# A change to a kernel

A Trainium2 kernel in raw Bass. Each change is traced through the code before it is run; then its result is given, and at the end why.

## The inputs

From the reference program:

~~~python
kernel_name = 'mk_macaron_d2_jaxref_r8_fcd4b0'
~~~

The reference program's inputs, by name, type and shape:

~~~text
L0_attn_x: float32 [16, 256, 128]
L0_attn_Wq: float32 [256, 128]
L0_attn_bq: float32 [256]
L0_attn_Wk: float32 [256, 128]
L0_attn_bk: float32 [256]
L0_attn_Wv: float32 [128, 128]
L0_attn_bv: float32 [128]
L0_attn_Wo: float32 [128, 128]
L0_attn_bo: float32 [128]
L0_attn_head_norm_w: float32 [16, 8]
L0_attn_lq1: float32 [16, 8]
L0_attn_lk1: float32 [16, 8]
L0_attn_lq2: float32 [16, 8]
L0_attn_lk2: float32 [16, 8]
L0_ffn_router_w: float32 [8, 128]
L0_ffn_experts_bias: float32 [8]
L0_ffn_w1: float32 [8, 128, 256]
L0_ffn_w3: float32 [8, 128, 256]
L0_ffn_w2: float32 [8, 256, 128]
L0_ffn_sw1: float32 [1, 128, 256]
L0_ffn_sw3: float32 [1, 128, 256]
L0_ffn_sw2: float32 [1, 256, 128]
L1_attn_q_w: float32 [128, 128]
L1_attn_k_w: float32 [128, 128]
L1_attn_v_w: float32 [128, 128]
L1_attn_o_w: float32 [128, 128]
L1_attn_cs_w1: float32 [32, 128]
L1_attn_cs_b1: float32 [32]
L1_attn_cs_w2: float32 [16, 32]
L1_attn_cs_b2: float32 [16]
L1_attn_decay_params: float32 [16, 8]
L1_ffn_ln_gamma: float32 [128]
L1_ffn_ln_beta: float32 [128]
L1_ffn_fc1_q: int32 [128, 512]
L1_ffn_fc1_scales: float32 [1, 512]
L1_ffn_fc1_bias: float32 [512]
L1_ffn_fc2_q: int32 [512, 128]
L1_ffn_fc2_scales: float32 [4, 128]
L1_ffn_fc2_bias: float32 [128]
~~~

## The kernel

This version passes the check below. Parts that the changes do not touch are left out, as marked.

~~~python
from contextlib import ExitStack
import numpy as np
import concourse.bass as bass
from concourse import mybir
F32 = mybir.dt.float32
F32R = mybir.dt.float32r
F16 = mybir.dt.float16
BF16 = mybir.dt.bfloat16
I32 = mybir.dt.int32
ALU = mybir.AluOpType
ACT = mybir.ActivationFunctionType
AX = mybir.AxisListType
P = 128
# ... lines 14 to 16 left out
REGION = 4096 + 256
PAD = 16
SLOT = 256
SLOTS = 39
ROW = 2 * P + 4
NO_TOKEN = 1 << 20
LAMBDA_INIT = 0.8 - 0.6
# ... lines 24 to 31 left out
    def sem(self, name):
        sem = self.nc.alloc_semaphore(f"{self.prefix}_{name}")
        self.sems.append(sem)
        return sem
    def sb(self, name, shape, dt):
        return self.ctx.enter_context(self.nc.sbuf_tensor(f"{self.prefix}_{name}", shape, dt))
    def ps(self, name, shape, dt):
        return self.ctx.enter_context(self.nc.psum_tensor(f"{self.prefix}_{name}", shape, dt))
def wait_apart(engine, sem, value, made):
    if not isinstance(value, int):
        value = engine.compute_val(value)
        engine.wait_ge(made, 1)
    engine.wait_ge(sem, value)
class Steps:
    def __init__(self, engine, sem, per_round):
        self.engine, self.sem, self.per_round = engine, sem, per_round
    def begin(self, g):
        self.g, self.k = g, 0
    def __call__(self, instruction, apart=None):
        instruction.then_inc(self.sem, 1)
        self.k += 1
        value = self.g * self.per_round + self.k
        if apart is None:
            self.engine.wait_ge(self.sem, value)
        else:
            wait_apart(self.engine, self.sem, value, apart)
    def end(self):
        assert self.k == self.per_round, self.k
class ExpertWeights:
    def __init__(self, nc, ctx, w, tiles):
        self.w = w
        D, E = w["router_T"].shape
        NE, H = E + 1, w["w1"].shape[2]
        NC = H // P
        nm = Names(nc, ctx, "exp")
# ... lines 67 to 74 left out
        self.earlier = nm.sb("earlier", [P, P], F16)
# ... lines 76 to 84 left out
        self.before = nm.sb("before", [P, P], F32)
        self.consts_in = nm.sem("consts_in")
        rows = E * REGION + P * PAD + P
        pairs = 2 * P * tiles
        self.xs = nc.dram_tensor("exp_xs", [rows, ROW], F16, kind="Internal").ap()
# ... lines 90 to 102 left out
def sorted_moe(nc, tag, x, ident, neghalf, made, ew, first_layer, fetched_here, x_in=None, later=None):
# ... lines 104 to 108 left out
    NT = x.shape[1] - TG
    NG = NT // TG
    TB = 2 * TG
    BATCHES = [(0, 1), (1, 2)] + [(g, g + 2) for g in range(2, NG, 2)]
    NB = len(BATCHES)
# ... lines 114 to 126 left out
    with ExitStack() as ctx:
        nm = Names(nc, ctx, tag)
# ... lines 129 to 151 left out
        rows = nm.sb("rows", [P, 2, NT], I32)
# ... lines 153 to 232 left out
        x_added = nm.sem("x_added")
# ... lines 234 to 603 left out
        def _(pe):
# ... lines 605 to 646 left out
            def shared_down(g):
# ... lines 648 to 650 left out
                for t in range(TG):
                    n = 0
                    cols = slice(t * P, (t + 1) * P)
# ... lines 654 to 686 left out
            def expert_down(s):
# ... lines 688 to 691 left out
                for j in range(J):
                    n = 0
                    for c in range(NC):
                        cols = slice(c * SLOT + j * P, c * SLOT + (j + 1) * P)
# ... lines 696 to 735 left out
class LaterWeights:
    def __init__(self, nc, ctx, w):
        self.w = w
        F = w["fc1_q"].shape[1]
        NF, (D, CS) = w["wv_f"].shape[0], w["cs_w1T"].shape
        nm = Names(nc, ctx, "later")
# ... lines 742 to 745 left out
        self.cols = nm.sb("cols", [P, 2 + F // P], F32)
# ... lines 747 to 753 left out
        D, QKV = w["wqkv"].shape
        HD = w["rope_cos"].shape[2]
        self.wqkv = nm.sb("wqkv", [P, QKV], F32)
        self.qkv_bias = nm.sb("qkv_bias", [P, QKV], F32)
        self.diff_wo = nm.sb("diff_wo", [P, P], F32)
        self.wo_bias = nm.sb("wo_bias", [P, P], F32)
        self.head_w = nm.sb("head_w", [P, 1], F32)
        self.rope_cos = nm.sb("rope_cos", [P, 2, HD], F32)
        self.rope_sin = nm.sb("rope_sin", [P, 2, HD], F32)
# ... lines 763 to 792 left out
def dequantized_weights(nc, ctx, later):
    F = later.q1.shape[1]
    NC = F // P
    nm = Names(nc, ctx, "deq")
    q1, q2, s1, s2, cols, bias2 = later.q1, later.q2, later.s1, later.s2, later.cols, later.bias2
# ... lines 798 to 832 left out
def quantized_ffn(nc, tag, x, ident, neghalf, made, w, out_tiles=None, stored=None):
    NC = w["hi1"].shape[1] // P
    NG = x.shape[1] // TG - 1
    with ExitStack() as ctx:
        nm = Names(nc, ctx, tag)
# ... lines 838 to 883 left out
        def _(pool):
# ... lines 885 to 890 left out
            def add_bias(g):
                pool.wait_ge(x_kept, g + 1)
                xs = x[:, g * TG:(g + 1) * TG]
# ... lines 894 to 907 left out
        def _(a):
# ... lines 909 to 913 left out
            def silu(g, c):
# ... lines 915 to 917 left out
                nc.scalar.activation(y[:, g % 2, c], y_ps[:, c], ACT.Silu, bias=w["bias1"][:, c:c + 1]).then_inc(y_ready, 1)
            def keep_x(g):
                a.wait_ge(keep_ready, g + 1)
                a.wait_ge(hn_ready, g + 1)
                for t in range(TG):
                    xt = x[:, g * TG + t]
# ... lines 924 to 935 left out
        def _(dve):
# ... lines 937 to 969 left out
            def low(g):
                dve.wait_ge(hT_hi_ready, g + 1)
                nc.vector.tensor_tensor(hT_lo[:, g % 2], t_ps[:], hT_hi[:, g % 2].bitcast(F32), ALU.subtract).then_inc(hT_ready, 1)
            def add_z(g):
                dve.wait_ge(z_ready, g + 1)
                dve.wait_ge(x_biased, g + 1)
                xs = x[:, g * TG:(g + 1) * TG].rearrange("p t d -> p (t d)")
                nc.vector.scalar_tensor_tensor(xs, z_ps[:, g % 2], 0.25, xs, ALU.mult, ALU.add).then_inc(z_added, 1)
# ... lines 978 to 1002 left out
        def _(pe):
# ... lines 1004 to 1019 left out
            def down(g):
# ... lines 1021 to 1023 left out
                for t in range(TG):
                    cols = slice(t * P, (t + 1) * P)
                    for c in range(NC):
                        last = nc.tensor.matmul(z_ps[:, g % 2, cols], y[:, g % 2, c, cols], w["w2"][:, c], start=(c == 0), stop=(c == NC - 1))
# ... lines 1028 to 1037 left out
def diff_attention(nc, tag, x, ident, neghalf, made, later, ew):
    HEADS, HD = 16, 8
    MAPS = 2 * HEADS
    CH = MAPS // 4
    S = 2 * P
    NB = (x.shape[1] - TG) // 2
    STEPS = 24
    HALF = 12
    LAG = 4
# ... lines 1047 to 1053 stand in the diff
    with ExitStack() as ctx:
        nm = Names(nc, ctx, tag)
        qkv_bias, wo_bias, head_w, lam_in = later.qkv_bias, later.wo_bias, later.head_w, later.lam_in
        rope_cos, rope_sin = later.rope_cos, later.rope_sin
        wqkv_hi = nm.sb("wqkv_hi", [P, QKV], F32R)
        wqkv_lo = nm.sb("wqkv_lo", [P, QKV], F32R)
        wo = nm.sb("wo", [P, P], F32)
# ... lines 1061 to 1067 stand in the diff
        mv = nm.sb("mv", [P, 2, 2], F32)
        var = nm.sb("var", [P, 2], F32)
        rstd = nm.sb("rstd", [P, 2], F32)
# ... lines 1071 to 1077 stand in the diff
        by_sin = nm.sb("by_sin", [P, 2, 2 * MAPS, HD], F32)
        rot = nm.sb("rot", [P, 2, 2 * MAPS, HD], F32)
        q_pack = nm.sb("q_pack", [P, 2, 2, MAPS, PACK], F16)
        k_pack = nm.sb("k_pack", [P, 2, MAPS, PACK], F16)
        qT = nm.sb("qT", [P, 2, CH, S], F16)
        qmT = nm.sb("qmT", [P, 2, CH, S], F16)
        kT = nm.sb("kT", [P, CH, S], F16)
        k_one = nm.sb("k_one", [P, 2, 4, CH, S], F16)
# ... lines 1086 to 1092 stand in the diff
        rms = nm.sb("rms", [P, 2, HEADS], F32)
        on = nm.sb("on", [P, 2, HEADS, HD], F32)
        onT = nm.sb("onT", [P, S], F32)
# ... lines 1096 to 1098 left out
        m_ps = nm.ps("m_ps", [P, 2, 512], F32)
        m16 = [m_ps[:, i].bitcast(F16) for i in range(2)]
# ... lines 1101 to 1104 left out
        packs_ready = nm.sem("packs_ready")
        prepared = nm.sem("prepared")
# ... lines 1107 to 1110 left out
        d_own = nm.sem("d_own")
        var_ready = nm.sem("var_ready")
        rstd_ready = nm.sem("rstd_ready")
        xn_ready = nm.sem("xn_ready")
        xT_in_psum = nm.sem("xT_in_psum")
# ... lines 1116 to 1124 stand in the diff
        pack_lo_q = nm.sem("pack_lo_q")
        packT_in_psum = nm.sem("packT_in_psum")
        packT_ready = nm.sem("packT_ready")
# ... lines 1128 to 1130 left out
        qmT_in_psum = nm.sem("qmT_in_psum")
# ... lines 1132 to 1135 left out
        v_ready = nm.sem("v_ready")
# ... lines 1137 to 1139 left out
        o_weighted = nm.sem("o_weighted")
# ... lines 1141 to 1144 left out
        onT_ready = nm.sem("onT_ready")
        y_in_psum = nm.sem("y_in_psum")
        x_added = nm.sem("x_added")
# ... lines 1148 to 1151 left out
        def below(b, n):
            return isinstance(b, int) and b < n
        def unit(u):
            half, k = divmod(u, HALF)
# ... lines 1156 to 1159 left out
        def _(sp):
            sp.wait_ge(packs_ready, 6)
            def turn(A, B, C, D, par):
                if A is None:
                    return
                if below(A, 2) and A == 1:
                    sp.wait_ge(packs_ready, 7)
                for half in range(2):
                    wait_apart(sp, packT_ready, A * 4 + (4 if half else 1), made)
                    if C is not None:
                        wait_apart(sp, st_ready, C * STEPS + HALF * (half + 1), made)
                    for r in range(4):
                        rows, ch = slice(32 * r, 32 * r + 32), slice(4 * half, 4 * half + 4)
                        sp.dma_start(k_one[rows, par, r, ch], kT[rows, ch]).then_inc(k_one_ready[half], 16)
                if ew and A + 2 < NB:
# ... lines 1175 to 1178 left out
            for half in range(2):
                sp.wait_ge(k_one_ready[half], NB * 64)
        @block.gpsimd
        def _(pool):
# ... lines 1183 to 1185 left out
            def rms_of(b, half, j):
                if j == 0:
# ... lines 1188 to 1193 stand in the diff
            pool.wait_ge(packs_ready, 4)
            nc.gpsimd.memset(v[:, :, :, :, HD:HD + 1].rearrange("p a b c d -> p (a b c) d"), 1.0).then_inc(packs_ready, 1)
            nc.gpsimd.memset(k_pack[:, :, :, 3 * HD:3 * HD + 1].rearrange("p a b c -> p (a b) c"), 1.0).then_inc(packs_ready, 1)
            def turn(A, B, C, D, par):
                for u in range(STEPS):
                    if C is not None:
                        key, m0, n = unit(u)
                        wait_apart(pool, exp_ready, C * STEPS + u + 1, made)
                        pr = prob[:, u % RING].rearrange("p (m q) -> p m q", m=n)[:, :, 0:P]
# ... lines 1203 to 1210 stand in the diff
                                                               q_pack[:, par, j, :, 0:HD], ALU.subtract)
                            last.then_inc(pack_lo_q, 1)
                        if u == 21:
# ... lines 1214 to 1231 stand in the diff
                        rms_of(D, 1, u - 7)
            turns(pool, turn)
        @block.scalar
        def _(a):
            a.wait_ge(lam_summed, 1)
            nc.scalar.activation(lam_exp[:], lam_sum[:], ACT.Exp).then_inc(lam_exped, 1)
            def turn(A, B, C, D, par):
                for u in range(STEPS):
                    if D is not None and u == 3:
                        a.wait_ge(pv_done, (D + 1) * PAIRS)
                        a.wait_ge(o_in_psum, D * 2 + 1)
                        nc.scalar.activation(oT[:, 0], ot_ps[:, 0], ACT.Copy).then_inc(oT_copied, 1)
                    if C is not None:
                        a.wait_ge(st_ready, C * STEPS + u + 1)
                        if not (below(C, 1) and u < RING):
                            a.wait_ge(pv_done, C * PAIRS + (u - RING) // 2 + 1)
                        nc.scalar.activation(prob[:, u % RING], st_ps[:, u % 2], ACT.Exp, scale=SCALE).then_inc(exp_ready, 1)
                        if u == 1:
                            a.wait_ge(qmT_in_psum, C * 2 + 2)
                            nc.scalar.activation(qmT[:, par, :, 0:P], m16[1].rearrange("p (c q) -> p c q", q=P),
                                                 ACT.Copy).then_inc(qmT_ready, 1)
                        if u == 14:
                            a.wait_ge(pv_done, C * PAIRS + PAIRS // 2)
                            if not below(C, 1):
                                a.wait_ge(o_in_psum, C * 2)
                            nc.scalar.activation(oT[:, 0], ot_ps[:, 0], ACT.Copy).then_inc(oT_copied, 1)
                    if D is not None:
                        if u == 13:
# ... lines 1260 to 1285 stand in the diff
                                for half in range(2):
                                    a.wait_ge(k_one_ready[half], A * 64)
                            nc.scalar.activation(kT[:, 0:4], m16[0].rearrange("p (c q) -> p c q", q=S),
                                                 ACT.Copy).then_inc(packT_ready, 1)
                        if u in (20, 21):
                            j = u - 20
                            a.wait_ge(packT_in_psum, A * 4 + 2 + j)
                            nc.scalar.activation(qT[:, par, :, j * P:(j + 1) * P], m16[1 - j].rearrange("p (c q) -> p c q", q=P),
                                                 ACT.Copy).then_inc(packT_ready, 1)
                    if B is not None and u == 22:
                        a.wait_ge(qmT_in_psum, B * 2 + 1)
                        nc.scalar.activation(qmT[:, 1 - par, :, P:], m16[1].rearrange("p (c q) -> p c q", q=P),
                                             ACT.Copy).then_inc(qmT_ready, 1)
                    if A is not None and u == 23:
                        a.wait_ge(packT_in_psum, A * 4 + 4)
                        nc.scalar.activation(kT[:, 4:8], m16[0].rearrange("p (c q) -> p c q", q=S),
                                             ACT.Copy).then_inc(packT_ready, 1)
            turns(a, turn)
        @block.vector
        def _(dve):
# ... lines 1306 to 1312 stand in the diff
                    last = nc.vector.bn_stats(stats[:, j], x[:, b * 2 + j])
                a_step(last, made)
# ... lines 1315 to 1322 left out
            once(nc.vector.tensor_copy(wqkv_hi[:], later.wqkv[:]))
            nc.vector.tensor_reduce(lam_sum[:], lam_in[:, 0:2], op=ALU.add, axis=AX.X).then_inc(lam_summed, 1)
            nc.vector.tensor_tensor(wqkv_lo[:], later.wqkv[:], wqkv_hi[:].bitcast(F32), ALU.subtract)
# ... lines 1326 to 1336 stand in the diff
                if i == 0:
                    dve.wait_ge(fetched, A * 16)
                else:
                    dve.wait_ge(fetch_added, A * 4 - 2)
                for t in range(2):
                    n = A * 2 + 2 + t
                    nc.vector.scalar_tensor_tensor(x[:, n], yg[:, t, i], ew.gate[:, i, n:n + 1], x[:, n],
                                                   ALU.mult, ALU.add).then_inc(fetch_added, 1)
            def maxima(B, u, par):
                dve.wait_ge(s_ready, B * STEPS + u + 1)
                j, m0, n = (1, 2 * u, 2) if u < 16 else (0, 4 * (u - 16), 4)
                nc.vector.tensor_reduce(q_pack[:, par, j, m0:m0 + n, 3 * HD], s_ps[:, u % 2].rearrange("p (m k) -> p m k", m=n),
# ... lines 1349 to 1371 stand in the diff
                        dve.wait_ge(pv_done, (D + 1) * PAIRS if u == 3 else C * PAIRS + PAIRS // 2)
                        if u == 3:
                            dve.wait_ge(o_in_psum, D * 2 + 1)
                        elif not below(C, 1):
                            dve.wait_ge(o_in_psum, C * 2)
                        nc.vector.tensor_copy(oT[:, 1], ot_ps[:, 1]).then_inc(oT_copied, 1)
# ... lines 1378 to 1385 stand in the diff
                        if u == 20:
                            statistics(A + 1)
                        if u == 0:
                            dve.wait_ge(rstd_ready, A + 1)
                            for j in range(2):
                                last = nc.vector.tensor_scalar(xn[:, j], x[:, A * 2 + j], mv[:, j, 0:1], rstd[:, j:j + 1],
                                                               ALU.subtract, ALU.mult)
                            last.then_inc(xn_ready, 1)
                        if u == 3:
                            dve.wait_ge(xT_hi_ready, A + 1)
# ... lines 1396 to 1425 stand in the diff
                                                               k_pack[:, j, :, 0:HD], ALU.subtract)
                            last.then_inc(pack_lo, 1)
                    if D is not None:
                        if u == 6:
                            weigh(D, 1)
                            combine(D, 1)
                            d_step.end()
                        if u == 10:
                            dve.wait_ge(rms_ready, D * 4 + 4)
                            nc.vector.tensor_tensor(on[:].rearrange("p j h d -> p (j h) d"), o[:].rearrange("p j h d -> p (j h) d"),
                                                    rms[:].rearrange("p j h -> p (j h)").unsqueeze(2).broadcast_to([P, 2 * HEADS, HD]),
                                                    ALU.mult).then_inc(on_ready, 1)
                        if u == 15:
                            dve.wait_ge(y_in_psum, D + 1)
# ... lines 1440 to 1454 stand in the diff
            def scores(B, u, par):
                if not (below(B, 1) and u < 2):
                    pe.wait_ge(max_ready, B * STEPS + u - 1)
                if u == 0:
                    pe.wait_ge(packT_ready, B * 4 + 3)
                    pe.wait_ge(k_one_ready[0], B * 64 + 64)
                if u == 8:
                    pe.wait_ge(k_one_ready[1], B * 64 + 64)
# ... lines 1463 to 1491 left out
            def values(b, pair, par):
                u = 2 * pair
                pe.wait_ge(prob_ready, b * STEPS + u + 2)
                if u == 0:
                    pe.wait_ge(v_ready, b + 1)
# ... lines 1497 to 1501 left out
                for part in ((1,) if key else (1, 0)):
                    for w in (u, u + 1):
                        _, m0, n = unit(w)
                        pr = prob[:, w % RING].rearrange("p (m q) -> p m q", m=n)
                        for i in range(n):
                            c, r = divmod((m0 + i) % 16, 4)
                            col = (c % 2) * S + part * P
                            src = pr[:, i, 0:P] if key else pr[:, i, part * P:(part + 1) * P]
                            last = nc.tensor.matmul(ot_ps[32 * r:32 * r + 32, c // 2, col:col + P],
                                                    v[:, par, key, (m0 + i) // 2], src,
                                                    start=bool(key) and c % 2 == 0, stop=not key, skip_group_check=True)
                last.then_inc(pv_done, 1)
            def turn(A, B, C, D, par):
                for u in range(STEPS):
                    if B is not None:
                        scores(B, u, 1 - par)
                    if C is not None:
                        if u == 0:
                            pe.wait_ge(max_ready, (C + 1) * STEPS)
                            pe.wait_ge(qmT_ready, C * 2 + 1)
                            for c in range(CH):
                                last = nc.tensor.transpose(m16[1][:, c * P:(c + 1) * P],
                                                           q_pack[:, par, 0, 4 * c:4 * c + 4].rearrange("p m e -> p (m e)"), ident_h[:])
                            last.then_inc(qmT_in_psum, 1)
                        scores_T(C, u, par)
                    if u % 2 == 0 and u >= LAG and C is not None:
# ... lines 1528 to 1534 stand in the diff
                        for j in range(2):
                            last = nc.tensor.transpose(m_ps[:, 0, j * P:(j + 1) * P], xn[:, j], ident[:])
                        last.then_inc(xT_in_psum, 1)
                    if (u == 5 and D is not None) or (u == 16 and C is not None):
                        b, half = (D, 1) if u == 5 else (C, 0)
                        pe.wait_ge(oT_copied, (b * 2 + half + 1) * 2)
                        if u == 5:
                            if A is not None:
                                pe.wait_ge(xT_ready, A + 1)
                            if C is not None:
                                pe.wait_ge(qmT_ready, C * 2 + 2)
                            pe.wait_ge(o_weighted, D * 2 + 1)
# ... lines 1547 to 1555 stand in the diff
                                                           oT[:, c // 2, (c % 2) * S + j * P:(c % 2) * S + (j + 1) * P], ident[:])
                        last.then_inc(o_in_psum, 1)
                    if u in (7, 10) and A is not None:
# ... lines 1559 to 1586 stand in the diff
                        if u == 18:
                            pe.wait_ge(pack_lo, A + 1)
                            if C is not None:
                                pe.wait_ge(o_weighted, C * 2 + 1)
                        else:
                            pe.wait_ge(packT_ready, A * 4 + 3)
                        for c in range(4):
                            for j in range(2):
                                last = nc.tensor.transpose(m16[0][:, c * S + j * P:c * S + (j + 1) * P],
                                                           k_pack[:, j, 4 * (h4 + c):4 * (h4 + c) + 4].rearrange("p m e -> p (m e)"), ident_h[:])
                        last.then_inc(packT_in_psum, 1)
                    if A is not None and u in (19, 20):
                        j = u - 19
                        pe.wait_ge(pack_lo_q, A + 1)
                        if j == 1:
                            pe.wait_ge(packT_ready, A * 4 + 1)
                        for c in range(CH):
                            last = nc.tensor.transpose(m16[1 - j][:, c * P:(c + 1) * P],
                                                       q_pack[:, par, j, 4 * c:4 * c + 4].rearrange("p m e -> p (m e)"), ident_h[:])
                        last.then_inc(packT_in_psum, 1)
                    if B is not None and u == 21:
                        pe.wait_ge(max_ready, B * STEPS + 16)
                        if A is not None:
                            pe.wait_ge(packT_ready, A * 4 + 2)
                        elif C is not None:
                            pe.wait_ge(o_weighted, C * 2 + 1)
                        for c in range(CH):
                            last = nc.tensor.transpose(m16[1][:, c * P:(c + 1) * P],
                                                       q_pack[:, 1 - par, 1, 4 * c:4 * c + 4].rearrange("p m e -> p (m e)"), ident_h[:])
                        last.then_inc(qmT_in_psum, 1)
            turns(pe, turn)
def linear_attention(nc, tag, x, ident, neghalf, made, later):
# ... lines 1619 to 1621 left out
    S = 2 * P
# ... lines 1623 to 1627 left out
    with ExitStack() as ctx:
        nm = Names(nc, ctx, tag)
        w_in, c_in, wo, cs2, b1, rows = later.lin_w, later.lin_c, later.lin_wo, later.lin_cs2, later.lin_b1, later.lin_rows
# ... lines 1631 to 1660 left out
        prepared = nm.sem("prepared")
# ... lines 1662 to 1681 left out
        v_ready = nm.sem("v_ready")
# ... lines 1683 to 1685 left out
        x_added = nm.sem("x_added")
# ... lines 1687 to 1720 left out
        def _(a):
            a.wait_ge(later.lin_in, later.LIN_LOADS)
            nc.scalar.activation(tbase[:], rows[:, 1:2], ACT.Tanh, scale=0.5).then_inc(base_ready, 1)
# ... lines 1724 to 1731 left out
            def high(g, b):
                a.wait_ge(xT_in_psum, g + 1)
                nc.scalar.activation(xT_hi[:, b], tkq_ps[:], ACT.Copy).then_inc(xT_hi_ready, 1)
# ... lines 1735 to 1737 left out
            def decay(g, b):
# ... lines 1739 to 1744 left out
                nc.scalar.activation(inside, th[:].rearrange("p (s t) -> p s t", t=S)[:, :, 1:], ACT.Identity,
                                     bias=lam_shift[:, 0:1], scale=lam_scale[:, 0:1]).then_inc(lam_raw, 1)
# ... lines 1747 to 1780 left out
        def _(dve):
            once = Steps(dve, once_own, 0)
# ... lines 1783 to 1838 left out
            def add_out(g, b):
                dve.wait_ge(y_used, (g + 1) * NF)
                xs = x[:, bass.ds(g * TG, TG)].rearrange("p t d -> p (t d)")
# ... lines 1842 to 1925 left out
def build(nc, phases, x_d, const, ins, out_d):
    T = x_d.shape[0] * x_d.shape[1] // P
    with ExitStack() as ctx:
        nm = Names(nc, ctx, "all")
# ... lines 1930 to 1933 left out
        made = nm.sem("made")
# ... lines 1935 to 2002 left out
    half = a["L0_attn_head_norm_w"].shape[1] // 2
    freq = (1.0 / np.float32(10000.0) ** (np.arange(half, dtype=np.float32) / np.float32(half))).astype(np.float32)
    angle = np.arange(2 * P, dtype=np.float32)[:, None] * freq[None]
    cos, sin = np.cos(angle), np.sin(angle)
# ... lines 2007 to 2038 left out
~~~

## The check

Each version is built for the chip and then run in the instruction-level simulator with its race detector on. The run must end, and the outputs must be finite and agree with the reference within bounds. A version can fail by a data race, a semaphore race, a deadlock, NaN or inf, wrong values, a read of memory that it has not written, or a refusal by the build. The simulator fills memory that was never written with NaN and refuses most reads of bytes that still belong to an earlier tile.

## Change 1, to the kernel above

~~~diff
--- before.py
+++ after.py
@@ -1047,7 +1047,9 @@
     RING = 6
     PAIRS = STEPS // 2
     QKV = 3 * MAPS * HD - MAPS * HD // 2
-    W2 = QKV // 2
+    QK = MAPS * HD
+    PARTS = ((0, QK), (QK, QKV))
+    LO = 32
     SCALE = HD ** -0.5
     PACK = 32
     RMS_EPS = 1e-6
@@ -1061,7 +1063,7 @@
         ident_bf = nm.sb("ident_bf", [P, P], BF16)
         ident_h = nm.sb("ident_h", [P, P], F16)
         mask = nm.sb("mask", [P, 4, P], BF16)
-        branch = nm.sb("branch", [P, HEADS, 2], F32)
+        branch = nm.sb("branch", [P, HEADS], F32)
         lam_sum = nm.sb("lam_sum", [P, 2, HEADS], F32)
         lam_exp = nm.sb("lam_exp", [P, 2, HEADS], F32)
         stats = nm.sb("stats", [P, 2, 6], F32)
@@ -1071,7 +1073,9 @@
         xn = nm.sb("xn", [P, 2, P], F32)
         xT_hi = nm.sb("xT_hi", [P, S], F32R)
         xT_lo = nm.sb("xT_lo", [P, S], F32R)
-        qk = nm.sb("qk", [P, 2, 2 * MAPS, HD], F32)
+        bias_rows = nm.sb("bias_rows", [2 * LO, QKV], F32R)
+        wo_rows = nm.sb("wo_rows", [2 * LO, P], F32R)
+        two_ones = nm.sb("two_ones", [2 * LO, P], F32R)
         v_new = nm.sb("v_new", [P, 2, HEADS, HD], F32)
         v = nm.sb("v", [P, 2, 2, HEADS, PACK], F32)
         by_cos = nm.sb("by_cos", [P, 2, 2 * MAPS, HD], F32)
@@ -1086,7 +1090,7 @@
         prob = nm.sb("prob", [P, RING, 512], F32)
         oT = nm.sb("oT", [P, 2, 512], F32)
         inv = nm.sb("inv", [P, 2, MAPS // 2], F32)
-        weighted = nm.sb("weighted", [P, 2, MAPS, HD], F32)
+        weighted = nm.sb("weighted", [P, 2, 2, HEADS // 2, 2, HD], F32)
         o = nm.sb("o", [P, 2, HEADS, HD], F32)
         osq = nm.sb("osq", [P, 2, HEADS, HD], F32)
         ms = nm.sb("ms", [P, 2, HEADS], F32)
@@ -1116,9 +1120,8 @@
         xT_hi_ready = nm.sem("xT_hi_ready")
         xT_ready = nm.sem("xT_ready")
         qkv_in_psum = nm.sem("qkv_in_psum")
-        qkv_ready = nm.sem("qkv_ready")
-        cos_ready = nm.sem("cos_ready")
-        sin_ready = nm.sem("sin_ready")
+        rope_taken = nm.sem("rope_taken")
+        v_taken = nm.sem("v_taken")
         rot_ready = nm.sem("rot_ready")
         pack_hi = nm.sem("pack_hi")
         pack_lo = nm.sem("pack_lo")
@@ -1188,6 +1191,12 @@
                     pool.wait_ge(ms_ready, b * 2 + half + 1)
                 heads = slice(8 * half, 8 * half + 8)
                 nc.gpsimd.tensor_tensor(rms[:, j, heads], ms[:, j, heads], neghalf[:, 0:8], ALU.pow).then_inc(rms_ready, 1)
+            def keep_v(b, par):
+                new = v_new[:].rearrange("p j h d -> p (j h) d")
+                to = v[:, par].rearrange("p j h w -> p (j h) w")
+                nc.gpsimd.tensor_copy(to[:, :, HD + 1:2 * HD + 1], new)
+                nc.gpsimd.tensor_tensor(v[:, par, :, :, 0:HD], v_new[:],
+                                        branch[:].unsqueeze(1).unsqueeze(3).broadcast_to([P, 2, HEADS, HD]), ALU.mult).then_inc(v_ready, 1)
             scale_of(0)
             nc.gpsimd.memset(v[:], 0.0).then_inc(packs_ready, 1)
             nc.gpsimd.memset(k_one[:, 0].bitcast(F32), 0.0).then_inc(packs_ready, 1)
@@ -1203,8 +1212,8 @@
                         nc.gpsimd.affine_select(out=pr, in_=pr, compare_op=ALU.is_ge, fill=0.0, base=0,
                                                 pattern=[[0, n], [1, P]], channel_multiplier=-1).then_inc(prob_ready, 1)
                     if A is not None:
-                        if u == 15:
-                            wait_apart(pool, pack_hi, A * 4 + 2, made)
+                        if u == 14:
+                            wait_apart(pool, pack_hi, A * 4 + 4, made)
                             nc.gpsimd.memset(q_pack[:, par, :, :, 3 * HD], 0.0)
                             for j in range(2):
                                 last = nc.gpsimd.tensor_tensor(q_pack[:, par, j, :, HD:2 * HD], rot[:, j, 0:MAPS],
@@ -1214,18 +1223,19 @@
                             scale_of(A + 1)
                         if u in (9, 12):
                             j = (u - 9) // 3
-                            pool.wait_ge(qkv_ready, A * 2 + j + 1)
-                            nc.gpsimd.tensor_tensor(by_cos[:, j], qk[:, j],
-                                                    rope_cos[:, j].unsqueeze(1).broadcast_to([P, 2 * MAPS, HD]),
-                                                    ALU.mult).then_inc(cos_ready, 1)
+                            pool.wait_ge(rope_taken, A * 2 + j + 1)
+                            if not below(A, 1):
+                                pool.wait_ge(pack_lo, A)
+                            nc.gpsimd.tensor_tensor(rot[:, j], by_cos[:, j], by_sin[:, j], ALU.add).then_inc(rot_ready, 1)
                     if below(A, 1) and u == STEPS - 1:
                         nc.gpsimd.memset(k_one[:, 1].bitcast(F32), 0.0).then_inc(packs_ready, 1)
                     if B is not None and u == 4:
                         if D is not None:
                             wait_apart(pool, pv_done, (D + 1) * PAIRS, made)
-                        wait_apart(pool, qkv_ready, B * 2 + 2, made)
-                        nc.gpsimd.tensor_copy(v[:, 1 - par, :, :, 0:HD].rearrange("p j h d -> p (j h) d"),
-                                              v_new[:].rearrange("p j h d -> p (j h) d")).then_inc(v_ready, 1)
+                        if below(B, 1):
+                            pool.wait_ge(prepared, 1)
+                        wait_apart(pool, v_taken, B * 2 + 2, made)
+                        keep_v(B, 1 - par)
                     if D is not None and u in (1, 2):
                         rms_of(D, 0, u - 1)
                     if D is not None and u in (7, 8):
@@ -1260,26 +1270,31 @@
                             a.wait_ge(onT_in_psum, D + 1)
                             nc.scalar.activation(onT[:], m_ps[:, 0, 0:S], ACT.Copy).then_inc(onT_ready, 1)
                     if A is not None:
-                        if u == 3:
+                        if u == 2:
                             a.wait_ge(xT_in_psum, A + 1)
                             nc.scalar.activation(xT_hi[:], m_ps[:, 0, 0:S], ACT.Copy).then_inc(xT_hi_ready, 1)
-                        if u == 14:
-                            a.wait_ge(rot_ready, A + 1)
-                            if below(A, 1):
-                                a.wait_ge(packs_ready, 6)
-                            if C is not None:
-                                a.wait_ge(qmT_in_psum, C * 2 + 2)
-                            for j in range(2):
-                                src = rot[:, j, 0:MAPS].unsqueeze(2).broadcast_to([P, MAPS, 2, HD])
-                                dst = q_pack[:, par, j].rearrange("p m (r d) -> p m r d", d=2 * HD)[:, :, :, 0:HD]
-                                nc.scalar.activation(dst, src, ACT.Copy).then_inc(pack_hi, 1)
-                        if u == 15:
-                            if not below(A, 1):
-                                a.wait_ge(packT_in_psum, A * 4)
-                            for j in range(2):
-                                src = rot[:, j, MAPS:].unsqueeze(2).broadcast_to([P, MAPS, 2, HD])
-                                dst = k_pack[:, j, :, 0:2 * HD].rearrange("p m (r d) -> p m r d", d=HD)
-                                nc.scalar.activation(dst, src, ACT.Copy).then_inc(pack_hi, 1)
+                        if u in (9, 11):
+                            j = (u - 9) // 2
+                            a.wait_ge(qkv_in_psum, A * 2 + j + 1)
+                            if B is not None:
+                                a.wait_ge(v_ready, B + 1)
+                            nc.scalar.activation(v_new[:, j].rearrange("p h d -> p (h d)"), m_ps[:, 1, QK:QKV - QK], ACT.Copy).then_inc(v_taken, 1)
+                        if u in (12, 13):
+                            j = u - 12
+                            a.wait_ge(rot_ready, A * 2 + j + 1)
+                            if j == 0:
+                                if below(A, 1):
+                                    a.wait_ge(packs_ready, 6)
+                                else:
+                                    a.wait_ge(packT_in_psum, A * 4)
+                                if C is not None:
+                                    a.wait_ge(qmT_in_psum, C * 2 + 2)
+                            src = rot[:, j, 0:MAPS].unsqueeze(2).broadcast_to([P, MAPS, 2, HD])
+                            dst = q_pack[:, par, j].rearrange("p m (r d) -> p m r d", d=2 * HD)[:, :, :, 0:HD]
+                            nc.scalar.activation(dst, src, ACT.Copy).then_inc(pack_hi, 1)
+                            src = rot[:, j, MAPS:].unsqueeze(2).broadcast_to([P, MAPS, 2, HD])
+                            dst = k_pack[:, j, :, 0:2 * HD].rearrange("p m (r d) -> p m r d", d=HD)
+                            nc.scalar.activation(dst, src, ACT.Copy).then_inc(pack_hi, 1)
                         if u == 19:
                             a.wait_ge(packT_in_psum, A * 4 + 1)
                             if not below(A, 1):
@@ -1306,7 +1321,7 @@
             once = Steps(dve, once_own, 0)
             once.begin(0)
             a_step = Steps(dve, a_own, 2)
-            d_step = Steps(dve, d_own, 10)
+            d_step = Steps(dve, d_own, 8)
             def statistics(b):
                 a_step.begin(b)
                 for j in range(2):
@@ -1326,11 +1341,16 @@
             nc.vector.tensor_scalar(wo[:], later.diff_wo[:], head_w[:, 0:1], 1.0 - LAMBDA_INIT, ALU.mult, ALU.mult)
             nc.vector.tensor_copy(ident_bf[:], ident[:])
             nc.vector.tensor_copy(ident_h[:], ident[:])
-            nc.vector.memset(branch[:, :, 0], 1.0)
+            once(nc.vector.memset(two_ones[:].bitcast(F32), 0.0))
+            nc.vector.memset(two_ones[0:1].bitcast(F32), 1.0)
+            nc.vector.memset(two_ones[LO:LO + 1].bitcast(F32), 1.0)
+            for rows, bias in ((bias_rows, qkv_bias), (wo_rows, wo_bias)):
+                once(nc.vector.tensor_copy(rows[:], bias[0:2 * LO]))
+                nc.vector.tensor_tensor(rows[LO:2 * LO], bias[LO:2 * LO], rows[LO:2 * LO].bitcast(F32), ALU.subtract)
             nc.vector.tensor_copy(mask[:], later.causal[:].unsqueeze(1).broadcast_to([P, 4, P]))
             dve.wait_ge(lam_exped, 1)
-            once(nc.vector.tensor_tensor(branch[:, :, 1], lam_exp[:, 1], lam_exp[:, 0], ALU.subtract))
-            nc.vector.tensor_scalar(branch[:, :, 1], branch[:, :, 1], -LAMBDA_INIT, None, ALU.add).then_inc(prepared, 1)
+            once(nc.vector.tensor_tensor(branch[:], lam_exp[:, 1], lam_exp[:, 0], ALU.subtract))
+            nc.vector.tensor_scalar(branch[:], branch[:], -LAMBDA_INIT, None, ALU.add).then_inc(prepared, 1)
             nc.vector.memset(q_pack[:].bitcast(F32), 0.0).then_inc(packs_ready, 1)
             nc.vector.memset(k_pack[:].bitcast(F32), 0.0).then_inc(packs_ready, 1)
             def add_fetched(A, i):
@@ -1349,23 +1369,36 @@
                                         op=ALU.max, axis=AX.X, negate=True).then_inc(max_ready, 1)
             def weigh(b, half):
                 d_step.begin(b)
-                d_step.k = 5 * half
+                d_step.k = 4 * half
                 dve.wait_ge(o_in_psum, b * 2 + half + 1)
-                om = m_ps[:].rearrange("p j (m d) -> p j m d", d=PACK)
-                d_step(nc.vector.reciprocal(inv[:], om[:, :, :, HD]))
-                br = branch[:, 8 * half:8 * half + 8].rearrange("p h r -> p (h r)").unsqueeze(1).broadcast_to([P, 2, 16])
-                d_step(nc.vector.tensor_tensor(inv[:], inv[:], br, ALU.mult))
-                nc.vector.tensor_tensor(weighted[:, :, 16 * half:16 * half + 16], om[:, :, :, 0:HD],
-                                        inv[:].unsqueeze(3).broadcast_to([P, 2, 16, HD]), ALU.mult).then_inc(o_weighted, 1)
+                d_step(nc.vector.reciprocal(inv[:], m_ps[:].rearrange("p j (m w) -> p j m w", w=PACK)[:, :, :, HD]))
+                cols = m_ps[:].rearrange("p j (h w) -> p (j h) w", w=2 * PACK)[:, :, HD + 1:2 * PACK - HD - 1]
+                om = cols.rearrange("p a (r c) -> p a r c", r=2)[:, :, :, 0:HD]
+                nc.vector.tensor_tensor(weighted[:, half].rearrange("p j h r d -> p (j h) r d"), om,
+                                        inv[:].rearrange("p j (h r) -> p (j h) r", r=2).unsqueeze(3).broadcast_to([P, HEADS, 2, HD]),
+                                        ALU.mult).then_inc(o_weighted, 1)
             def combine(b, half):
                 dve.wait_ge(o_weighted, b * 2 + half + 1)
                 heads = slice(8 * half, 8 * half + 8)
-                both = weighted[:, :, 16 * half:16 * half + 16].rearrange("p j (h r) d -> p j h r d", r=2)
+                both = weighted[:, half]
                 om, sq = o[:, :, heads], osq[:, :, heads]
                 d_step(nc.vector.tensor_tensor(om, both[:, :, :, 0], both[:, :, :, 1], ALU.add))
                 d_step(nc.vector.tensor_tensor(sq, om, om, ALU.mult))
                 d_step(nc.vector.tensor_reduce(ms[:, :, heads], sq, op=ALU.add, axis=AX.X))
                 nc.vector.tensor_scalar(ms[:, :, heads], ms[:, :, heads], 1.0 / HD, RMS_EPS, ALU.mult, ALU.add).then_inc(ms_ready, 1)
+            def rotate(A, j):
+                hf = HD // 2
+                if not below(A, 1):
+                    dve.wait_ge(rot_ready, A * 2)
+                dve.wait_ge(qkv_in_psum, A * 2 + j + 1)
+                qk = m_ps[:, :, 0:QK].rearrange("p b (m d) -> p b m d", d=HD)
+                cos = by_cos[:, j].rearrange("p (b m) d -> p b m d", b=2)
+                sin = by_sin[:, j].rearrange("p (b m) d -> p b m d", b=2)
+                nc.vector.tensor_tensor(cos, qk, rope_cos[:, j].unsqueeze(1).unsqueeze(1).broadcast_to([P, 2, MAPS, HD]), ALU.mult)
+                for lo, hi in ((0, hf), (hf, 0)):
+                    last = nc.vector.tensor_tensor(sin[:, :, :, lo:lo + hf], qk[:, :, :, hi:hi + hf],
+                                                   rope_sin[:, j, lo:lo + hf].unsqueeze(1).unsqueeze(1).broadcast_to([P, 2, MAPS, hf]), ALU.mult)
+                last.then_inc(rope_taken, 1)
             def turn(A, B, C, D, par):
                 for u in range(STEPS):
                     if (u == 3 and D is not None) or (u == 15 and C is not None):
@@ -1378,8 +1411,8 @@
                     if B is not None:
                         maxima(B, u, 1 - par)
                     if ew and A is not None:
-                        if u in (9, 14) and 1 <= A < NB - 1:
-                            add_fetched(A, (u - 9) // 5)
+                        if u in (12, 13) and 1 <= A < NB - 1:
+                            add_fetched(A, u - 12)
                         if u == 20 and 1 <= A < NB - 1:
                             dve.wait_ge(fetch_added, A * 4)
                     if A is not None:
@@ -1396,30 +1429,8 @@
                             nc.vector.tensor_tensor(xT_lo[:], m_ps[:, 0, 0:S], xT_hi[:].bitcast(F32),
                                                     ALU.subtract).then_inc(xT_ready, 1)
                         if u in (8, 11):
-                            j = (u - 8) // 3
-                            dve.wait_ge(qkv_in_psum, A * 2 + j + 1)
-                            if B is not None:
-                                dve.wait_ge(v_ready, B + 1)
-                            flat = qk[:, j].rearrange("p m d -> p (m d)")
-                            nc.vector.tensor_tensor(flat[:, 0:W2], m_ps[:, 0, 0:W2], qkv_bias[:, 0:W2], ALU.add)
-                            nc.vector.tensor_tensor(flat[:, W2:512], m_ps[:, 1, 0:512 - W2], qkv_bias[:, W2:512], ALU.add)
-                            nc.vector.tensor_tensor(v_new[:, j].rearrange("p h d -> p (h d)"), m_ps[:, 1, 512 - W2:W2],
-                                                    qkv_bias[:, 512:], ALU.add).then_inc(qkv_ready, 1)
-                        if u == 12:
-                            dve.wait_ge(qkv_ready, A * 2 + 2)
-                            hf = HD // 2
-                            for lo, hi in ((0, hf), (hf, 0)):
-                                last = nc.vector.tensor_tensor(by_sin[:, :, :, lo:lo + hf], qk[:, :, :, hi:hi + hf],
-                                                               rope_sin[:, :, lo:lo + hf].unsqueeze(2).broadcast_to([P, 2, 2 * MAPS, hf]),
-                                                               ALU.mult)
-                            last.then_inc(sin_ready, 1)
-                        if u == 13:
-                            dve.wait_ge(sin_ready, A + 1)
-                            dve.wait_ge(cos_ready, A * 2 + 2)
-                            flat = "p j m d -> p (j m d)"
-                            nc.vector.tensor_tensor(rot[:].rearrange(flat), by_cos[:].rearrange(flat), by_sin[:].rearrange(flat),
-                                                    ALU.add).then_inc(rot_ready, 1)
-                        if u == 16:
+                            rotate(A, (u - 8) // 3)
+                        if u == 15:
                             dve.wait_ge(pack_hi, A * 4 + 4)
                             for j in range(2):
                                 last = nc.vector.tensor_tensor(k_pack[:, j, :, 2 * HD:3 * HD], rot[:, j, MAPS:],
@@ -1440,15 +1451,12 @@
                             xs = x[:, bass.ds(D * 2, 2)]
                             nc.vector.tensor_tensor(xs, xs, m_ps[:, 1, 0:S].rearrange("p (j d) -> p j d", d=P),
                                                     ALU.add).then_inc(x_added, 1)
-                            dve.wait_ge(x_added, D * 2 + 1)
-                            nc.vector.tensor_tensor(xs, xs, wo_bias[:].unsqueeze(1).broadcast_to([P, 2, P]),
-                                                    ALU.add).then_inc(x_added, 1)
                     if C is not None and u == 17:
                         weigh(C, 0)
                     if C is not None and u == 18:
                         combine(C, 0)
             turns(dve, turn)
-            dve.wait_ge(x_added, 2 * NB)
+            dve.wait_ge(x_added, NB)
         @block.tensor
         def _(pe):
             pe.wait_ge(prepared, 1)
@@ -1528,7 +1536,7 @@
                         values(C, (u - LAG) // 2, par)
                     if u % 2 == 0 and u < LAG and D is not None:
                         values(D, (STEPS - LAG + u) // 2, 1 - par)
-                    if u == 2 and A is not None:
+                    if u == 1 and A is not None:
                         pe.wait_ge(xn_ready, A + 1)
                         if not below(A, 1):
                             pe.wait_ge(packT_ready, A * 4)
@@ -1547,9 +1555,10 @@
                         else:
                             if D is not None:
                                 pe.wait_ge(onT_ready, D + 1)
-                                pe.wait_ge(x_added, D * 2 + 1)
+                                pe.wait_ge(x_added, D + 1)
                             elif A is not None:
-                                pe.wait_ge(qkv_ready, A * 2 + 2)
+                                pe.wait_ge(rope_taken, A * 2 + 2)
+                                pe.wait_ge(v_taken, A * 2 + 2)
                         for j in range(2):
                             for c in range(4):
                                 last = nc.tensor.transpose(m_ps[:, j, c * P:(c + 1) * P],
@@ -1559,28 +1568,34 @@
                         j = (u - 7) // 3
                         pe.wait_ge(xT_ready, A + 1)
                         if j == 1:
-                            pe.wait_ge(qkv_ready, A * 2 + 1)
+                            pe.wait_ge(rope_taken, A * 2 + 1)
+                            pe.wait_ge(v_taken, A * 2 + 1)
                         else:
                             if C is not None:
                                 pe.wait_ge(qmT_ready, C * 2 + 2)
                             if D is not None:
                                 pe.wait_ge(o_weighted, D * 2 + 2)
-                        for part in range(2):
+                        for part, (lo, hi) in enumerate(PARTS):
+                            out = m_ps[:, part, 0:hi - lo]
+                            nc.tensor.matmul(out, two_ones[:], bias_rows[:, lo:hi], start=True, stop=False)
                             for i, (xt, wt) in enumerate(((xT_hi, wqkv_hi), (xT_hi, wqkv_lo), (xT_lo, wqkv_hi))):
-                                last = nc.tensor.matmul(m_ps[:, part, 0:W2], xt[:, j * P:(j + 1) * P],
-                                                        wt[:, part * W2:(part + 1) * W2], start=(i == 0), stop=(i == 2))
+                                last = nc.tensor.matmul(out, xt[:, j * P:(j + 1) * P], wt[:, lo:hi], start=False, stop=(i == 2))
                         last.then_inc(qkv_in_psum, 1)
                     if u == 12 and D is not None:
                         pe.wait_ge(on_ready, D + 1)
                         if A is not None:
-                            pe.wait_ge(qkv_ready, A * 2 + 2)
+                            pe.wait_ge(rope_taken, A * 2 + 2)
                         for j in range(2):
                             last = nc.tensor.transpose(m_ps[:, 0, j * P:(j + 1) * P], on[:, j].rearrange("p h d -> p (h d)"), ident[:])
                         last.then_inc(onT_in_psum, 1)
                     if u == 14 and D is not None:
                         pe.wait_ge(onT_ready, D + 1)
+                        if A is not None:
+                            pe.wait_ge(v_taken, A * 2 + 2)
                         for j in range(2):
-                            last = nc.tensor.matmul(m_ps[:, 1, j * P:(j + 1) * P], onT[:, j * P:(j + 1) * P], wo[:], start=True, stop=True)
+                            out = m_ps[:, 1, j * P:(j + 1) * P]
+                            nc.tensor.matmul(out, two_ones[:], wo_rows[:], start=True, stop=False)
+                            last = nc.tensor.matmul(out, onT[:, j * P:(j + 1) * P], wo[:], start=False, stop=True)
                         last.then_inc(y_in_psum, 1)
                     if A is not None and u in (18, 22):
                         h4 = 0 if u == 18 else 4
~~~

### Trace

1. Hunks in order.
- Constants: `W2` out; `QK`=256, `PARTS`=((0,256),(256,640)), `LO`=32; `QKV`=768-128=640.
- SBUF: `branch` [P,16]; `qk` out; new F32R `bias_rows` [64,640], `wo_rows` [64,128], `two_ones` [64,128]; `weighted` reshaped, same size.
- Semaphores: `qkv_ready`, `cos_ready`, `sin_ready` out; `rope_taken`, `v_taken` in.
- Pool: `keep_v` writes `v`; q low part at u=14; `rot` sum at u=9,12; new waits at u=4.
- ACT: `xT_hi` at u=2; `v_new` from `m_ps[:,1]` at u=9,11; packs at u=12,13.
- DVE: `d_step` 8; constants set up; `weigh`, `combine` rewritten; `rotate` at u=8,11; `add_fetched` at 12,13; k low part at 15; bias add out; `x_added` ends at `NB`.
- PE: xn transposes at u=1; new waits; bias matmuls open the qkv and wo groups.

2. Shapes. Part 0 fills columns 0:256 of bank 0, part 1 columns 0:384 of bank 1, both within 512. `qk = m_ps[:, :, 0:QK]` takes q from bank 0 and k from bank 1. `m_ps[:, 1, QK:QKV - QK]` is 256:384, 128 values, equal to `HEADS*HD`. The layout agrees.

3. Do two engines read one bank together? The bank indices rest on `m_ps` being [P,2,512] F32, one 2 KiB bank per index. First turn, A=0, j=0:
- PE u=7: matmuls into both banks, `last.then_inc(qkv_in_psum, 1)`, value 1.
- DVE u=8, `rotate(0,0)`: `dve.wait_ge(qkv_in_psum, A * 2 + j + 1)` = 1, then three `tensor_tensor` reading `m_ps[:, :, 0:QK]`, so bank 1 columns 0:256 on all 128 partitions.
- ACT u=9: `a.wait_ge(qkv_in_psum, A * 2 + j + 1)` = 1, `v_ready` only when B exists, then reads `m_ps[:, 1, QK:QKV - QK]`, bank 1 columns 256:384, all 128 partitions.

4. Is there any edge between these two readers? ACT does not wait on `rope_taken`; `rotate` waits on `rot_ready` and `qkv_in_psum`, not `v_taken`. `rot_ready` A*2 comes from the previous turn. In the first turn ACT's earlier instruction is the u=2 copy, and both readers are released by the same increment. In a middle turn ACT's Exp steps wait on `st_ready` and `pv_done` from PE; PE's first wait on `rope_taken` A*2+1 stands at u=10 after `scores_T(C, 10)`, so Exp u=9 and the copy behind it do not follow `rotate`. `v_ready` B+1 comes from pool u=4, earlier. For j=1 (PE u=10, DVE u=11, ACT u=11) PE first waits `rope_taken` A*2+2 at u=12; again no edge. Indirectly `maxima(B, 8)` precedes `rotate` on DVE, so `max_ready` for u=8 says nothing about it either. The Trainium skill, "PSUM — Partial Sum Buffer", states that a ScalarE read and a VectorE read of one bank and quadrant collide, even on disjoint columns, and that guarding must go by bank, not address. In the removed code DVE alone evacuated both banks. The two reads are unordered on bank 1 from the first turn.

5. `two_ones` and bias rows. The zero memset goes through `once`; the writes to partitions 0 and 32 start on quadrant boundaries. `once(tensor_copy(rows[:], ...))` precedes the subtract; both its SBUF inputs start at partition 32. Row 0 holds the rounded bias, row 32 the remainder, provided the bias is the same on every partition, as the old per-partition add needed. All 64 partitions are written, so no NaN enters the sum. `prepared` fires on a later DVE instruction and PE opens with `pe.wait_ge(prepared, 1)`. The memsets write an F32R tensor through an F32 view; the Trainium skill does not say whether the build accepts that as a float32r matmul operand.

6. PSUM groups. Each part starts with `start=True` on the bias matmul (K=64, M=128) in its own bank. At u=14 the j=0 group ends before j=1's start clears the bits of bank 1; the data stays. The group mixes an F32R and an F32 matmul, each with matching operands. No group loses its partial sum.

7. `keep_v` and `weigh`. `v` columns: 0:8 weighted by `branch`, 8 the ones, 9:17 plain. `cols` is 9:55 of a 64-wide head, 46 wide; r=0 gives 9:17 of map 0 (plain), r=1 starts at 32, columns 0:8 of map 1 (weighted). This equals the old weights 1 and -λ. `branch` is written before `prepared`; pool waits on it for B=0. The two pool writes have disjoint columns, both in one queue; `v_ready` rides on the second.

8. `v_new`. ACT writes for A after `v_ready` B+1; pool reads for B after `v_taken` B*2+2, two increments per turn. With B=A-1, pool u=4 needs 2A, reached in the previous turn. Closed both ways, no cycle.

9. `by_cos`, `by_sin`, `rot`. DVE rewrites after `rot_ready` A*2, both pool sums of A-1. Pool reads after `rope_taken` A*2+j+1. Pool overwrites `rot` after `pack_lo` A, which follows `pack_hi` 4A, so ACT's and DVE's reads are over. Pool's own read of `rot` at u=14 of the previous turn carries `pack_lo_q`, for which pool itself has no printed wait; later pool waits on `exp_ready` lead through PE's `pack_lo_q` wait at u=19 once C exists. For A=1, B=0: `rope_taken` 3 follows `qkv_in_psum` 3, issued by PE after its `pack_lo_q` 1 wait. Ordered.

10. Counts. `pack_hi`: two per j, four per turn; pool now waits 4A+4 since q packs are increments 1 and 3. `d_step`: 1 in `weigh` plus 3 in `combine` = 4 per half, 8 at `end()`. `x_added`: one per D; PE waits D+1, the tail `NB`. All agree.

11. Moved PE work. xn transposes at u=1 write bank 0 after `packT_ready` A*4, covering the u=23 `kT` copy; the previous `weigh(C,0)` is covered by the u=18 `o_weighted` wait. ACT reads bank 1 at u=1 and bank 0 at u=2, DVE bank 0 at u=3 after `xT_hi_ready`. PE u=12 writes bank 0 after `rope_taken` A*2+2; u=14 writes bank 1 after `v_taken` A*2+2 and, in queue order, the u=12 wait. u=16 with D follows those; without D it waits on both semaphores itself.

12. Wait cycles. ACT u=12,13 wait `rot_ready`, from pool u=9,12, which follow `exp_ready` for those u, already issued by ACT, and `rope_taken`. Pool u=14 waits on ACT u=13. DVE u=15 waits `pack_hi`, then copies `oT[:, 1]` first, on `pv_done`; PE's u=14 needs only `v_taken` and `onT_ready` from ACT u=11,13. `add_fetched` at 12,13 waits `fetched` and its own counter; the `fetched` increments are left out. No cycle appears.

13. Weighing. Shapes, counts and values close. One fault stands on printed lines: DVE's `rotate` and ACT's `v_new` copy read bank 1 of `m_ps` in the same quadrants, released by one `qkv_in_psum` increment with nothing between them, in every turn and first at A=0, j=0. The open build point of step 5 rests on unknown behaviour and ranks below. The forecast is a PSUM bank conflict reported as a data race.

Verdict before the run: it fails with a data race (chance of passing: 17 in 100).

### Result

The version failed with a data race.

~~~text
PsumBankConflict: PSUM bank conflict (core 0): Activation READ(diff_m_ps) and the earlier DVE READ(diff_m_ps) both use PSUM bank 7, partitions 0-31, and nothing orders them: the earlier instruction is DVE instruction #506 and engine Activation is only synchronized with DVE instructions through #503.
Prior Instruction I-10127 : DVE TensorTensor out=[dt.float32@diff_by_sin_set+4:[[1024, 128], [8, 64], [1, 4]]] in=[dt.float32@diff_m_ps_set:[[1024, 128], [512, 2], [8, 32], [1, 4]], dt.float32@later_rope_sin_set+4:[[16, 128], [0, 2], [0, 32], [1, 4]]] op=AluOpType.mult  update:S[diff_rope_taken]++1
Current Instruction I-8340 : ACT Activation wait:S[diff_qkv_in_psum]>=1 out=[dt.float32@diff_v_new_set:[[256, 128], [1, 128]]] in=[dt.float32@diff_m_ps_set+768:[[1024, 128], [1, 128]], 0, 1, 0] func=ActivationFunctionType.Copy  update:S[diff_v_taken]++1
~~~

## Trying a fix

Steps 3 and 4 found this: the current instruction is ACT's `v_new` copy, waiting only for `diff_qkv_in_psum` >= 1; DVE #506 is the last product in `rotate`, updating `rope_taken`. Both read bank 7. ACT must wait for `rope_taken` at both j.

~~~diff
--- before.py
+++ after.py
@@ -1277,4 +1277,5 @@
                             j = (u - 9) // 2
                             a.wait_ge(qkv_in_psum, A * 2 + j + 1)
+                            a.wait_ge(rope_taken, A * 2 + j + 1)
                             if B is not None:
                                 a.wait_ge(v_ready, B + 1)
~~~

Each `rotate` adds one to `rope_taken` on its last read, so count A*2+j+1 orders ACT's copy after all three products. PE already holds the next j until both counters rise. DVE reaches `rotate` at u=11 without needing ACT's u=11 copy, and ACT's u=12 already depended on it through `rot_ready`, so no wait cycle appears. The remaining risk is a hidden race or a fault in left-out lines. Chance of passing: 81 in 100.

The patched version passed the check.

The run confirms that the added wait orders the two reads in the check; the patched version was not run on a chip. It cures the fault at both j, keeps the rest of the change and gives up the overlap of the two reads. The forecast's "ACT's u=12 already depended on it through `rot_ready`" is false for the u=11 `rotate`: that dependence begins at u=13, with count A*2+2. No cycle follows from the slip.

## Why change 1 failed

The rule comes from the Trainium skill, "PSUM — Partial Sum Buffer": two engines on one bank and quadrant collide, read against read and on disjoint columns included, so the order has to go by bank and quadrant, not by address. A common wait on the producing matmul supplies none. Before the change DVE alone read the qkv result out of both banks, so its queue kept the reads apart. On a chip the harm comes when the reads overlap: by that page the run ends with status 1004 and colliding reads mostly return wrong data.

The trace in hindsight. Steps 3 and 4 decided it. Step 12 is false in "DVE u=15 waits `pack_hi`, then copies `oT[:, 1]` first": the `oT[:, 1]` copy stands at the top of the u loop, so it precedes the `pack_hi` wait. Step 12 also rested on left-out `fetched` increments, step 5 on the unprinted filling of `qkv_bias` and `wo_bias`. The build doubt of step 5 is settled: the failing version was built, and the patched version passed with `two_ones` and `bias_rows` as matmul operands. No second fault showed.

To carry over. When the emptying of a matmul result is split between ScalarE and VectorE, list the PSUM banks and quadrants that each one reads and, where they share one, look for a wait or a chain of waits from one reader to the other. A shared wait on the producer does not order them, and disjoint columns of one bank and quadrant still collide.
